# A change to a kernel

A Trainium2 kernel in raw Bass. Each change is traced through the code before it is run; then its result is given, and at the end why.

## The inputs

From the reference program:

~~~python
kernel_name = 'mk_sandwich_d1_jaxref_r2_b403cd'
_drawn_inputs = setup_inputs
def setup_inputs(seed: int=0):
    np.random.seed(seed)
    _w = jnp.asarray
    def _L0_attn_setup():
        import jax, jax.numpy as jnp
        import numpy as np
        H = 16
        W = 64
        NEG = -1000000000.0
        def _neighborhood(t, nb):
            tp = jnp.pad(t, ((0, 0), (W, W), (0, 0), (0, 0)))
            idx = jnp.arange(nb)[:, None] * W + jnp.arange(3 * W)[None, :]
            return tp[:, idx]
        key = jax.random.key(seed)
        k0, k1, k2 = jax.random.split(key, 3)
        B, N, C = (2, 2048, 512)
        x = jax.random.normal(k0, (B, N, C), dtype=jnp.float32)
        w_qkv = jax.random.normal(k1, (C, 3 * C), dtype=jnp.float32) * 0.02
        w_out = jax.random.normal(k2, (C, C), dtype=jnp.float32) * 0.02
        b_out = jnp.zeros((C,), dtype=jnp.float32)
        return {'x': x, 'w_qkv': w_qkv, 'w_out': w_out, 'b_out': b_out}
    _L0_attn_in = _L0_attn_setup()
    def _L0_ffn_setup():
        import jax, jax.numpy as jnp
        import numpy as np
        B, N, D = (4, 1024, 512)
        SPARSITY = 0.01
        key = jax.random.key(seed)
        k1, k2, k3 = jax.random.split(key, 3)
        x = jax.random.normal(k1, (B, N, D), dtype=jnp.float32)
        spatial = jax.random.normal(k2, (D, D), dtype=jnp.float32) * 0.02
        freq = jnp.fft.fft(spatial, axis=-1)
        k = int(D * SPARSITY)
        mag = jnp.abs(freq)
        kth = jax.lax.top_k(mag, k)[0][:, -1:]
        w_sparse = jnp.where(mag >= kth, freq, 0.0 + 0j)
        bias = jax.random.normal(k3, (D,), dtype=jnp.float32) * 0.01
        return {'x': x, 'w_freq_real': jnp.real(w_sparse).astype(jnp.float32), 'w_freq_imag': jnp.imag(w_sparse).astype(jnp.float32), 'bias': bias}
    _L0_ffn_in = _L0_ffn_setup()
    _d = {'L0_attn_x': _L0_attn_in['x'], 'L0_attn_w_qkv': _L0_attn_in['w_qkv'], 'L0_attn_w_out': _L0_attn_in['w_out'], 'L0_attn_b_out': _L0_attn_in['b_out'], 'L0_ffn_w_freq_real': _L0_ffn_in['w_freq_real'], 'L0_ffn_w_freq_imag': _L0_ffn_in['w_freq_imag'], 'L0_ffn_bias': _L0_ffn_in['bias']}
    _x0 = _d['L0_attn_x']
    _d['L0_attn_x'] = jax.random.normal(jax.random.fold_in(jax.random.key(seed), 1), (2, 8192, 512), dtype=_x0.dtype)
    del _x0
    return _d
def setup_inputs(seed=0):
    import zlib
    import numpy as np
    out = dict(_drawn_inputs(seed))
    spreads = {'L0_attn_b_out': (0.0, 0.1)}
    factors = {'L0_ffn_bias': 8.0}
    for name, (base, spread) in spreads.items():
        noise = np.random.default_rng([zlib.crc32(name.encode()), seed]).standard_normal(out[name].shape)
        drawn = base * np.exp(spread * noise) if base else spread * noise
        out[name] = jnp.asarray(drawn.astype(out[name].dtype))
    for name, factor in factors.items():
        out[name] = (out[name] * factor).astype(out[name].dtype)
    return out
~~~

## The kernel

This version passes the check below. Parts that the changes do not touch are left out, as marked.

~~~python
import numpy as np
import concourse.bass as bass
from concourse import mybir
from contextlib import ExitStack
F32 = mybir.dt.float32
F32R = mybir.dt.float32r
BF16 = mybir.dt.bfloat16
ACT = mybir.ActivationFunctionType
ALU = mybir.AluOpType
AX = mybir.AxisListType
P = 128
BATCH, SEQ, D = 2, 8192, 512
HEADS, WIN = 16, 64
DH = D // HEADS
SCALE = float(DH) ** -0.5
HALF = WIN // 2
TOK = BATCH * SEQ
KT = D // P
CHUNK = 512
NCHUNK = TOK // CHUNK
CPB = SEQ // CHUNK
TILES = CHUNK // P
SPAN = CHUNK + 2 * HALF
PSEQ = SEQ + 2 * HALF
NGLOB = SEQ // WIN
# ... lines 26 to 31 stand in the diff
    def banned(key, query):
        ok = (key - query >= 0) & (key - query <= WIN - 1)
        return np.where(ok, 0.0, NEG).astype(np.float32)
    part = np.arange(P)[:, None]
    return banned(np.arange(P + WIN)[None, :], part)
def dft():
    n = np.arange(D)
# ... lines 39 to 61 stand in the diff
        rstd = [sb(f"rstd{u}", [P, TILES], F32) for u in range(2)]
        mhalf = sb("mhalf_a", [P, TILES], F32)
        pt = [ctx.enter_context(nc.psum_tensor(f"pt{i}", [P, KT, P], F32)) for i in range(2)]
# ... lines 65 to 71 stand in the diff
        inited = sem("inited")
        held = sem("held")
        bn_done, aggr_done = sem("bn_done"), sem("aggr_done")
        ve_done, rstd_done = sem("ve_done"), sem("rstd_done")
# ... lines 76 to 83 stand in the diff
                eng.wait_ge(s, c * per + off)
        def chunks(eng, body, first):
            first()
            for c in range(2):
                body(c, c, 2)
            with eng.Fori(1, NCHUNK // 2 - 1) as pair:
                for u in range(2):
                    body(pair * 2 + u, u, 2)
            body(NCHUNK - 2, 0, 1)
            body(NCHUNK - 1, 1, 0)
# ... lines 94 to 113 stand in the diff
                            sp.dma_start(kd[:, at:at + HALF].rearrange("(a p) n -> p a n", p=P),
# ... lines 115 to 124 stand in the diff
                        sp.dma_start(xb[u][:], x_v[:, bass.ds((c + 2) * TILES, TILES), :]).then_inc(x_loaded[u], 16)
                    sp.wait_ge(ev_act, c * (NOUT + TILES) + NOUT + TILES)
                    sp.wait_ge(ev_dve, c * NOUT + NOUT)
                    pad_at = c * CHUNK + (c // CPB) * (PSEQ - SEQ) + HALF
                    for src, qd, kd in ((o_hi[u], q_hi_d, k_hi_d), (o_lo[u], q_lo_d, k_lo_d)):
                        sp.dma_start(qd.rearrange("(a p) n -> p a n", p=P)[:, :, bass.ds(c * CHUNK, CHUNK)],
                                     src[:, 0:KT, :].bitcast(F32)).then_inc(stored[u], 16)
                        sp.dma_start(kd.rearrange("(a p) n -> p a n", p=P)[:, :, bass.ds(pad_at, CHUNK)],
# ... lines 133 to 146 stand in the diff
                pool.memset(negs[:], NEG).then_inc(inited, 1)
                pool.memset(mhalf[:], -0.5).then_inc(inited, 1)
                pool.wait_ge(inited, 3)
                def rstds(c, u):
                    pool.wait_ge(aggr_done, c * TILES + TILES)
                    pool.sem_inc(held, 1)
                    pool.tensor_scalar(ve[u][:], mv[u][:, :, 1], EPS, None, ALU.add).then_inc(ve_done, 1)
                    pool.wait_ge(ve_done, c + 1)
                    pool.tensor_tensor(rstd[u][:], ve[u][:], mhalf[:], ALU.pow).then_inc(rstd_done, 1)
                def body(c, u, follow):
                    pool.wait_ge(ev_act, c * (NOUT + TILES) + NOUT)
                    pool.wait_ge(ev_dve, c * NOUT + NOUT)
                    for src, dst in ((o_hi[u], kg_hi), (o_lo[u], kg_lo)):
                        pool.tensor_copy(dst[:, :, bass.ds(c * (CHUNK // WIN), CHUNK // WIN)],
                                         src[:, KT:NOUT, ::WIN].bitcast(F32)).then_inc(kg_copied, 1)
                    if follow == 2:
                        rstds(c + 2, u)
# ... lines 164 to 173 stand in the diff
                        at_least(act, mm_done, NOUT + TILES, c, -(NOUT + TILES))
                    nc.scalar.activation(ht_hi[u][:, :, t * P:(t + 1) * P], pt[t % 2][:], ACT.Copy).then_inc(t_hi, 1)
                def body(c, u, follow):
                    if not isinstance(c, int) or c >= 2:
# ... lines 178 to 199 stand in the diff
                    nc.vector.bn_aggr(mv[u][:, t, :], bn[u][:, t, :]).then_inc(aggr_done, 1)
# ... lines 201 to 206 left out
                def t_evac(c, u, t):
                    dve.wait_ge(t_hi, c * TILES + t + 1)
                    if t == 0:
                        at_least(dve, mm_done, NOUT + TILES, c, -(NOUT + TILES))
# ... lines 211 to 223 stand in the diff
                            norm(c + 1, 1 - u, t)
                    if not isinstance(c, int) or c >= 2:
# ... lines 226 to 239 stand in the diff
                pe.wait_ge(ident_loaded, 16)
                def transposes(c, u, t):
# ... lines 242 to 245 left out
                    last.then_inc(t_done, 1)
                def body(c, u, follow):
# ... lines 248 to 253 stand in the diff
                            at_least(pe, ev_dve, NOUT, c, off * NOUT + p + 1)
# ... lines 255 to 266 left out
                        last.then_inc(mm_done, 1)
                        if follow and o % 3 == 1:
                            transposes(c + 1, 1 - u, o // 3)
# ... lines 270 to 305 stand in the diff
                            pe.wait_ge(ab_done, n - 3)
                        for k in range(KT):
                            nc.tensor.matmul(ps[n % 4][:], l0[:, k, a * P:(a + 1) * P], r0[:, k, :], start=k == 0, stop=False)
                            last = nc.tensor.matmul(ps[n % 4][:], l1[:, k, a * P:(a + 1) * P], r1[:, k, :], start=False, stop=k == KT - 1)
                        last.then_inc(mm_done, 1)
# ... lines 311 to 358 stand in the diff
        s_inv = sb("s_inv", [P, 2, CHUNK // DH], F32)
        r_loc, r_glob = sb("r_loc", [P, CHUNK], F32), sb("r_glob", [P, CHUNK], F32)
        o_loc = [sb(f"o_loc{u}", [P, CHUNK], F32) for u in range(2)]
# ... lines 362 to 387 stand in the diff
        y_stored = [sem(f"y_stored{i}") for i in range(TILES)]
# ... lines 389 to 401 left out
        rs_done = [sem(f"rsb_done{s}") for s in range(3)]
# ... lines 403 to 410 stand in the diff
                eng.wait_ge(s, n)
# ... lines 412 to 441 left out
        UNITS = [(*it, hp) for it in ORDER if it[0] in ("loc", "glob", "last", "mt", "tr") for hp in range(1 + (it[0] == "loc"))]
# ... lines 443 to 446 left out
        def max_banks(u):
            first, second = 2 * u % 3, (2 * u + 1) % 3
            return first, second, min(first, second), max(first, second)
# ... lines 450 to 473 stand in the diff
                    sp.dma_start(vw[g][:], v_d[pad_at:pad_at + CHUNK, cols].rearrange("(t p) d -> p t d", p=P)).then_inc(v_loaded[g], 16)
# ... lines 475 to 483 stand in the diff
                        at_least(sp, z_done, (s - 1) * TILES + i + 1)
                        row = s * CHUNK + i * P
                        sp.dma_start(xb[:, i, :], x.rearrange("b n d -> (b n) d")[row:row + P, :]).then_inc(x_loaded[i], 16)
                    if name == "pvgo" and s + GROUPS < STEPS:
                        sp.wait_ge(pvgo_done, s + 1)
# ... lines 489 to 495 stand in the diff
                                     yb[:, i, :]).then_inc(y_stored[i], 16)
                for it in ORDER:
                    item(*it)
                for i in range(TILES):
# ... lines 500 to 512 stand in the diff
                    pool.tensor_tensor(rs[k][:, i:i + 1], ve[k][:, i:i + 1], mhalf[:], ALU.pow).then_inc(rs_done[k], 1)
# ... lines 514 to 516 left out
                def item(name, s, i):
                    if name == "loc":
                        early, late = p_loc[:, i, :, WIN if i == 0 else 0:P], p_loc[:, i, :, WIN:MW]
                        pool.wait_ge(sc_exped, unit(s, "loc", i, 1) + 1)
                        pool.affine_select(early, early, [[0, 4], [1, WIN if i == 0 else P]], ALU.is_ge, 0.0,
                                           base=WIN - 1 if i == 0 else -1, channel_multiplier=-1).then_inc(early_cut, 1)
# ... lines 523 to 547 left out
                    if name == "za":
                        pool.wait_ge(ln_done[2], n)
                        pool.tensor_tensor(yb[:, i, :], yb[:, i, :], xb[:, i, :], ALU.add).then_inc(z_done, 1)
                for it in ORDER:
                    item(*it)
# ... lines 553 to 564 stand in the diff
                def item(name, s, i):
# ... lines 566 to 608 left out
                    if name == "tr":
# ... lines 610 to 612 left out
                        nc.scalar.activation(th[:, i % 2, :, :].rearrange("p k n -> p (k n)"), ps_sc[n % 2][:], ACT.Copy).then_inc(sc_exped, 1)
                    if name == "z":
                        norm(2, s, i, yb[:, i, :], yb[:, i, :])
                for it in ORDER:
# ... lines 617 to 628 stand in the diff
                    dve.wait_ge(bn_done[k], n)
                    nc.vector.bn_aggr(mv[k][:, i, :], bn[k][:, i, :]).then_inc(aggr_done[k], 1)
                    dve.wait_ge(aggr_done[k], n)
                    nc.vector.tensor_scalar(ve[k][:, i:i + 1], mv[k][:, i, 1:2], EPS, None, ALU.add).then_inc(ve_done[k], 1)
                def item(name, s, i):
# ... lines 634 to 651 left out
                    if name in ("rglob", "rloc"):
                        kind, dst = (1, r_glob) if name == "rglob" else (0, r_loc)
# ... lines 654 to 685 left out
                    if name == "ffna":
                        dve.wait_ge(ffn_mm, n)
                        nc.vector.tensor_tensor(yb[:, i, :], ps_misc[:], bf[:], ALU.add).then_inc(z_added, 1)
# ... lines 689 to 691 left out
                for it in ORDER:
# ... lines 693 to 702 stand in the diff
                    return bass.AP(local.tensor, local.offset, [*local.ap[:1], [SPAN - i * P, 2], [1, MW]])
                def bank_free(n):
                    at_least(pe, sc_exped, n - 1)
                    if n > 1 and UNITS[n - 2][0] == "tr":
                        _, c, i, _ = UNITS[n - 2]
# ... lines 708 to 714 left out
                def item(name, s, i):
                    g = s % GROUPS
                    if name == "max":
                        u = 8 * s + i
                        tile, pair = i // 2, i % 2
                        first, second, low, high = max_banks(u)
# ... lines 721 to 794 left out
                    if name in ("out", "ffn"):
# ... lines 796 to 798 left out
                        if name == "out":
                            pe.wait_ge(otl_done, (s + 1) * GROUPS)
                            a_hi, a_lo, w_hi, w_lo = ot_hi, ot_lo, wo_hi, wo_lo
                            pick = lambda t: t[:, k, tile * P:(tile + 1) * P]
                        else:
                            pe.wait_ge(tl_done, s * TILES + tile + 1)
                            a_hi, a_lo, w_hi, w_lo = th, tl, m_hi, m_lo
# ... lines 806 to 820 left out
def build(nc, x, w_qkv, w_out, b_out, w_real, w_imag, b_ffn, dft_d, mask_d, ident_d, out):
    dram = lambda n, shape: nc.dram_tensor(n, shape, F32, kind="Internal").ap()
    q_hi_d, q_lo_d = dram("q_hi_d", (D, TOK)), dram("q_lo_d", (D, TOK))
    k_hi_d, k_lo_d = dram("k_hi_d", (D, BATCH * PSEQ)), dram("k_lo_d", (D, BATCH * PSEQ))
# ... lines 825 to 837 stand in the diff
# ... lines 838 to 849 left out
~~~

## The check

Each version is built for the chip and then run in the instruction-level simulator with its race detector on. The run must end, and the outputs must be finite and agree with the reference within bounds. A version can fail by a data race, a semaphore race, a deadlock, NaN or inf, wrong values, a read of memory that it has not written, or a refusal by the build. The simulator fills memory that was never written with NaN and refuses most reads of bytes that still belong to an earlier tile.

## Change 1, to the kernel above

~~~diff
--- before.py
+++ after.py
@@ -26,6 +26,10 @@
 GROUPS = HEADS // 4
 ROWS_MAX = 3 * DH + 1
 ROWS_EXP = 3 * DH + 3
+KROW = SPAN + NGLOB
+PADS = 9 * BATCH
+CONST_MADE = 5 + 3 * GROUPS
+CONST_LOADS = 16 * (2 + 2 * GROUPS)
 NEG = -1e30
 EPS = 1e-5
 def masks():
@@ -39,23 +43,23 @@
     angle = 2.0 * np.pi * ((n[:, None] * n[None, :]) % D) / D
     c, s = np.cos(angle), np.sin(angle)
     return np.stack([c, s, c / D, -s / D]).astype(np.float32)
-def project_phase(nc, x, w_qkv, q_hi_d, q_lo_d, k_hi_d, k_lo_d, v_d, kg_hi_d, kg_lo_d, bias_d, ident_d):
+def project_phase(nc, x, w_qkv, q_hi_d, q_lo_d, k_hi_d, k_lo_d, v_d, kg_hi_d, kg_lo_d, bias_d, ident_d,
+                  xb, v0, qk0, ident, w_real, w_imag, dft_d, spec_loaded, stores):
     NOUT = 2 * KT
+    PIECES = 3 * KT
     with ExitStack() as ctx:
         sb = lambda n, s, d: ctx.enter_context(nc.sbuf_tensor(n, s, d))
         sem = lambda n: ctx.enter_context(nc.semaphore(n))
+        o_hi = [qk0, sb("o_hi1", [P, NOUT, CHUNK], F32R)]
+        o_lo = [sb(f"o_lo{u}", [P, NOUT, CHUNK], F32R) for u in range(2)]
+        o_v = [v0, sb("o_v1", [P, TILES, D], F32)]
+        kg_hi = sb("kg_hi", [P, KT, BATCH * NGLOB], F32R)
+        kg_lo = sb("kg_lo", [P, KT, BATCH * NGLOB], F32R)
+        ht_hi = [sb(f"ht_hi{u}", [P, KT, CHUNK], F32R) for u in range(2)]
+        ht_lo = [sb(f"ht_lo{u}", [P, KT, CHUNK], F32R) for u in range(2)]
         w_hi = sb("w_hi", [P, KT, 3 * D], F32R)
         w_lo = sb("w_lo", [P, KT, 3 * D], F32R)
-        w_raw = sb("w_raw", [P, 2, D], F32)
-        xb = [sb(f"xb{u}", [P, TILES, D], F32) for u in range(2)]
-        ht_hi = [sb(f"ht_hi{u}", [P, KT, CHUNK], F32R) for u in range(2)]
-        ht_lo = [sb(f"ht_lo{u}", [P, KT, CHUNK], F32R) for u in range(2)]
-        o_hi = [sb(f"o_hi{u}", [P, NOUT, CHUNK], F32R) for u in range(2)]
-        o_lo = [sb(f"o_lo{u}", [P, NOUT, CHUNK], F32R) for u in range(2)]
-        o_v = [sb(f"o_v{u}", [P, TILES, D], F32) for u in range(2)]
-        kg_hi = sb("kg_hi", [P, KT, BATCH * NGLOB], F32R)
-        kg_lo = sb("kg_lo", [P, KT, BATCH * NGLOB], F32R)
-        ident = sb("ident_a", [P, P], F32)
+        w_raw = o_v[1]
         bn = [sb(f"bn{u}", [P, TILES, 6], F32) for u in range(2)]
         mv = [sb(f"mv{u}", [P, TILES, 2], F32) for u in range(2)]
         ve = [sb(f"ve{u}", [P, TILES], F32) for u in range(2)]
@@ -65,7 +69,8 @@
         po = [ctx.enter_context(nc.psum_tensor(f"po{i}", [P, D], F32)) for i in range(6)]
         zero = sb("zero", [P, D], F32)
         negs = sb("negs", [1, HALF], F32)
-        raw_loaded = [sem(f"raw_loaded{i}") for i in range(2)]
+        raw_loaded = [sem(f"raw_loaded{i}") for i in range(TILES)]
+        first_loaded = [sem(f"first_loaded{t}") for t in range(TILES)]
         w_hi_done, w_lo_done = sem("w_hi_done"), sem("w_lo_done")
         ident_loaded = sem("ident_loaded")
         x_loaded = [sem(f"x_loaded{u}") for u in range(2)]
@@ -76,8 +81,8 @@
         xn_done = sem("xn_done")
         t_done, t_hi, t_lo = sem("t_done"), sem("t_hi"), sem("t_lo")
         mm_done, ev_act, ev_dve = sem("mm_done"), sem("ev_act"), sem("ev_dve")
-        stored = [sem(f"stored{u}") for u in range(2)]
-        kg_copied, kg_stored, pads = sem("kg_copied"), sem("kg_stored"), sem("pads")
+        stored, kg_stored, pads = stores
+        kg_copied = sem("kg_copied")
         x_v = x.rearrange("b (n p) d -> p (b n) d", p=P)
         def at_least(eng, s, per, c, off):
             if not isinstance(c, int) or per * c + off > 0:
@@ -94,20 +99,23 @@
         with nc.Block() as block:
             @block.sync
             def _(sp):
-                for n in range(3 * KT):
-                    if n >= 2:
-                        sp.wait_ge(w_hi_done, n - 1)
-                        sp.wait_ge(w_lo_done, n - 1)
-                    if n == 1:
+                def piece(n):
+                    if n >= TILES:
+                        sp.wait_ge(w_hi_done, n - TILES + 1)
+                        sp.wait_ge(w_lo_done, n - TILES + 1)
+                    part, kt = n // KT, n % KT
+                    sp.dma_start(w_raw[:, n % TILES, :],
+                                 w_qkv[kt * P:(kt + 1) * P, part * D:(part + 1) * D]).then_inc(raw_loaded[n % TILES], 16)
+                for t in range(TILES):
+                    sp.dma_start(xb[0][:, t, :], x_v[:, t, :]).then_inc(first_loaded[t], 16)
+                    if t == 0:
                         sp.dma_start(ident[:], ident_d).then_inc(ident_loaded, 16)
-                    if n == 2:
-                        for u in range(2):
-                            sp.dma_start(xb[u][:], x_v[:, u * TILES:(u + 1) * TILES, :]).then_inc(x_loaded[u], 16)
-                    kt, part = n // 3, n % 3
-                    sp.dma_start(w_raw[:, n % 2, :],
-                                 w_qkv[kt * P:(kt + 1) * P, part * D:(part + 1) * D]).then_inc(raw_loaded[n % 2], 16)
+                for n in range(TILES):
+                    piece(n)
+                sp.dma_start(xb[1][:], x_v[:, TILES:2 * TILES, :]).then_inc(x_loaded[1], 16)
+                for n in range(TILES, PIECES):
+                    piece(n)
                 sp.wait_ge(inited, 3)
-                n_pads = 0
                 for b in range(BATCH):
                     for at in (b * PSEQ, b * PSEQ + HALF + SEQ):
                         for kd in (k_hi_d, k_lo_d):
@@ -115,10 +123,8 @@
                                          zero[:, 0:KT * HALF].rearrange("p (a n) -> p a n", a=KT)).then_inc(pads, 16)
                         sp.dma_start(v_d[at:at + HALF, :], zero[0:HALF, :]).then_inc(pads, 16)
                         sp.dma_start(bias_d[:, at:at + HALF], negs[:, :]).then_inc(pads, 16)
-                        n_pads += 4
                     sp.dma_start(bias_d[:, b * PSEQ + HALF:b * PSEQ + HALF + SEQ].rearrange("o (p n) -> (o p) n", p=P),
                                  zero[:, 0:SEQ // P]).then_inc(pads, 16)
-                    n_pads += 1
                 def body(c, u, follow):
                     if follow == 2:
                         sp.wait_ge(t_done, c * TILES + TILES)
@@ -133,14 +139,24 @@
                                      src[:, KT:NOUT, :].bitcast(F32)).then_inc(stored[u], 16)
                     sp.dma_start(v_d[bass.ds(pad_at, CHUNK), :].rearrange("(t p) d -> p t d", p=P),
                                  o_v[u][:]).then_inc(stored[u], 16)
-                chunks(sp, body, lambda: None)
+                def load_spectral():
+                    rows = lambda src: src.rearrange("(a p) n -> p a n", p=P)
+                    sp.wait_ge(t_done, NCHUNK * TILES)
+                    sp.dma_start(xb[0][:], rows(w_real)).then_inc(spec_loaded, 16)
+                    sp.dma_start(xb[1][:], rows(w_imag)).then_inc(spec_loaded, 16)
+                    sp.wait_ge(stored[0], 16 * 5 * NCHUNK // 2)
+                    sp.wait_ge(kg_copied, 2 * NCHUNK - 2)
+                    sp.dma_start(v0[:], rows(dft_d[0])).then_inc(spec_loaded, 16)
+                    for k in range(2):
+                        sp.dma_start(qk0[:, k * KT:(k + 1) * KT, :].bitcast(F32), rows(dft_d[1 + k])).then_inc(spec_loaded, 16)
+                def body_or_last(c, u, follow):
+                    if follow == 0:
+                        load_spectral()
+                    body(c, u, follow)
+                chunks(sp, body_or_last, lambda: None)
                 sp.wait_ge(kg_copied, 2 * NCHUNK)
                 sp.dma_start(kg_hi_d.rearrange("(a p) n -> p a n", p=P), kg_hi[:].bitcast(F32)).then_inc(kg_stored, 16)
                 sp.dma_start(kg_lo_d.rearrange("(a p) n -> p a n", p=P), kg_lo[:].bitcast(F32)).then_inc(kg_stored, 16)
-                sp.wait_ge(kg_stored, 32)
-                sp.wait_ge(pads, 16 * n_pads)
-                for u in range(2):
-                    sp.wait_ge(stored[u], 16 * 5 * NCHUNK // 2)
             @block.gpsimd
             def _(pool):
                 pool.memset(zero[:], 0.0).then_inc(inited, 1)
@@ -164,10 +180,10 @@
                 chunks(pool, body, lambda: [rstds(u, u) for u in range(2)])
             @block.scalar
             def _(act):
-                for n in range(3 * KT):
-                    kt, part = n // 3, n % 3
-                    act.wait_ge(raw_loaded[n % 2], 16 * (n // 2 + 1))
-                    nc.scalar.activation(w_hi[:, kt, part * D:(part + 1) * D], w_raw[:, n % 2, :], ACT.Copy).then_inc(w_hi_done, 1)
+                def piece(n):
+                    part, kt = n // KT, n % KT
+                    act.wait_ge(raw_loaded[n % TILES], 16 * (n // TILES + 1))
+                    nc.scalar.activation(w_hi[:, kt, part * D:(part + 1) * D], w_raw[:, n % TILES, :], ACT.Copy).then_inc(w_hi_done, 1)
                 def t_evac(c, u, t):
                     act.wait_ge(t_done, c * TILES + t + 1)
                     if t == 0:
@@ -178,22 +194,33 @@
                         act.wait_ge(stored[u], (c // 2) * 80)
                         act.wait_ge(kg_copied, c * 2 - 2)
                     for o in range(NOUT + TILES):
+                        if follow and o % 3 == 2:
+                            t_evac(c + 1, 1 - u, o // 3)
                         act.wait_ge(mm_done, c * (NOUT + TILES) + o + 1)
                         dst = o_hi[u][:, o, :] if o < NOUT else o_v[u][:, o - NOUT, :]
                         nc.scalar.activation(dst, po[o % 6][:], ACT.Copy).then_inc(ev_act, 1)
-                        if follow and o % 3 == 2:
-                            t_evac(c + 1, 1 - u, o // 3)
-                chunks(act, body, lambda: [t_evac(0, 0, t) for t in range(TILES)])
+                        if isinstance(c, int) and c == 0 and o < KT:
+                            piece(2 * KT + o)
+                def first():
+                    for n in range(KT):
+                        piece(n)
+                    for t in range(TILES):
+                        t_evac(0, 0, t)
+                    for n in range(KT, 2 * KT):
+                        piece(n)
+                chunks(act, body, first)
             @block.vector
             def _(dve):
-                for n in range(3 * KT):
-                    kt, part = n // 3, n % 3
+                def piece(n):
+                    part, kt = n // KT, n % KT
                     dve.wait_ge(w_hi_done, n + 1)
-                    nc.vector.tensor_tensor(w_lo[:, kt, part * D:(part + 1) * D], w_raw[:, n % 2, :],
+                    nc.vector.tensor_tensor(w_lo[:, kt, part * D:(part + 1) * D], w_raw[:, n % TILES, :],
                                             w_hi[:, kt, part * D:(part + 1) * D].bitcast(F32), ALU.subtract).then_inc(w_lo_done, 1)
                 def stats(c, u, t):
-                    if t == 0:
-                        dve.wait_ge(x_loaded[u], (c // 2) * 16 + 16)
+                    if isinstance(c, int) and c == 0:
+                        dve.wait_ge(first_loaded[t], 16)
+                    elif t == 0:
+                        dve.wait_ge(x_loaded[u], (c // 2) * 16 + 16 * u)
                     nc.vector.bn_stats(bn[u][:, t, :], xb[u][:, t, :]).then_inc(bn_done, 1)
                     dve.wait_ge(bn_done, c * TILES + t + 1)
                     dve.sem_inc(held, 1)
@@ -211,13 +238,18 @@
                     nc.vector.tensor_tensor(ht_lo[u][:, :, t * P:(t + 1) * P], pt[t % 2][:],
                                             ht_hi[u][:, :, t * P:(t + 1) * P].bitcast(F32), ALU.subtract).then_inc(t_lo, 1)
                 def first():
-                    for u in range(2):
-                        for t in range(TILES):
-                            stats(u, u, t)
+                    for t in range(TILES):
+                        stats(0, 0, t)
                     for t in range(TILES):
                         norm(0, 0, t)
+                    for n in range(KT):
+                        piece(n)
                     for t in range(TILES):
                         t_evac(0, 0, t)
+                    for n in range(KT, 2 * KT):
+                        piece(n)
+                    for t in range(TILES):
+                        stats(1, 1, t)
                 def body(c, u, follow):
                     if follow:
                         for t in range(TILES):
@@ -226,14 +258,16 @@
                         dve.wait_ge(stored[u], (c // 2) * 80)
                         dve.wait_ge(kg_copied, c * 2 - 2)
                     for o in range(NOUT + TILES):
+                        if follow and o % 3 == 2:
+                            t_evac(c + 1, 1 - u, o // 3)
                         if o < NOUT:
                             dve.wait_ge(ev_act, c * (NOUT + TILES) + o + 1)
                             nc.vector.tensor_tensor(o_lo[u][:, o, :], po[o % 6][:], o_hi[u][:, o, :].bitcast(F32),
                                                     ALU.subtract).then_inc(ev_dve, 1)
+                        if isinstance(c, int) and c == 0 and o < KT:
+                            piece(2 * KT + o)
                         if follow == 2 and o >= NOUT:
                             stats(c + 2, u, o - NOUT)
-                        if follow and o % 3 == 2:
-                            t_evac(c + 1, 1 - u, o // 3)
                 chunks(dve, body, first)
             @block.tensor
             def _(pe):
@@ -248,6 +282,8 @@
                     pe.wait_ge(t_hi, c * TILES + TILES)
                     pe.wait_ge(t_lo, c * TILES + TILES)
                     for o in range(NOUT + TILES):
+                        if isinstance(c, int) and c == 0 and o % KT == 0:
+                            pe.wait_ge(w_lo_done, o + KT)
                         p = (o - 6) % (NOUT + TILES)
                         off = 0 if o >= 6 else -1
                         if p < NOUT:
@@ -270,36 +306,91 @@
                 def first():
                     for t in range(TILES):
                         transposes(0, 0, t)
-                    pe.wait_ge(w_lo_done, 3 * KT)
                 chunks(pe, body, first)
-def spectral_phase(nc, w_real, w_imag, dft_d, w_out, m_hi, m_lo, wo_hi, wo_lo):
+class Stacks:
+    def __init__(self, nc, ctx, ident, dram):
+        sb = lambda n, s, d: ctx.enter_context(nc.sbuf_tensor(n, s, d))
+        sem = lambda n: ctx.enter_context(nc.semaphore(n))
+        self.dram = dram
+        self.qs = [sb(f"qs{g}", [P, 4, CHUNK], F32R) for g in range(GROUPS)]
+        self.ks_flat = [sb(f"ks{g}", [P, 4 * KROW + WIN], F32R) for g in range(GROUPS)]
+        self.ks = [k[:, 0:4 * KROW].rearrange("p (h n) -> p h n", h=4) for k in self.ks_flat]
+        self.ones = sb("ones", [P, 2, DH], F32)
+        self.mask = sb("mask", [P, P + WIN], BF16)
+        self.ident, self.ident_b = ident, sb("ident_b", [P, P], BF16)
+        self.bo, self.bf = sb("bo", [P, D], F32), sb("bf", [P, D], F32)
+        self.mhalf = sb("mhalf_b", [P, 1], F32)
+        self.const_made, self.const_loaded = sem("const_made"), sem("const_loaded")
+        self.mask_cast, self.ident_cast = sem("mask_cast"), sem("ident_cast")
+        self.st_loaded = [sem(f"st_loaded{g}") for g in range(GROUPS)]
+    def load(self, sp, c, g):
+        q_hi_d, q_lo_d, k_hi_d, k_lo_d, kg_hi_d, kg_lo_d, bias_d = self.dram
+        qs, ks, done = self.qs[g], self.ks[g], self.st_loaded[g]
+        pad_at = c * CHUNK + (c // CPB) * (PSEQ - SEQ)
+        glob_at = (c // CPB) * NGLOB
+        rows = slice(g * P, (g + 1) * P)
+        for r, (qd, kd, gd) in enumerate(((q_hi_d, k_hi_d, kg_hi_d), (q_hi_d, k_lo_d, kg_lo_d), (q_lo_d, k_hi_d, kg_hi_d))):
+            dst = slice(r * DH, (r + 1) * DH)
+            sp.dma_start(qs[dst, :, :].bitcast(F32),
+                         qd[rows, :].rearrange("(h p) n -> p h n", p=DH)[:, :, c * CHUNK:(c + 1) * CHUNK]).then_inc(done, 16)
+            sp.dma_start(ks[dst, :, 0:SPAN].bitcast(F32),
+                         kd[rows, :].rearrange("(h p) n -> p h n", p=DH)[:, :, pad_at:pad_at + SPAN]).then_inc(done, 16)
+            sp.dma_start(ks[dst, :, SPAN:KROW].bitcast(F32),
+                         gd[rows, :].rearrange("(h p) n -> p h n", p=DH)[:, :, glob_at:glob_at + NGLOB]).then_inc(done, 16)
+        sp.dma_start(ks[3 * DH:ROWS_MAX, :, 0:SPAN].bitcast(F32),
+                     bias_d[:, pad_at:pad_at + SPAN].rearrange("o (a n) -> o a n", a=1).to_broadcast([1, 4, SPAN])).then_inc(done, 16)
+def spectral_phase(nc, dft_d, w_out, b_out, b_ffn, ident_d, mask_d, m_hi, m_lo, wo_hi, wo_lo,
+                   xb, v0, qk0, spec_loaded, stores, stacks):
     with ExitStack() as ctx:
         sb = lambda n, s, d: ctx.enter_context(nc.sbuf_tensor(n, s, d))
         sem = lambda n: ctx.enter_context(nc.semaphore(n))
-        wr, wi, wo = (sb(n, [P, KT, D], F32) for n in ("wr", "wi", "wo_raw"))
-        tr = [sb(f"dft{i}", [P, KT, D], F32) for i in range(4)]
+        wr, wi = xb
+        tr = [v0[:], qk0[:, 0:KT, :].bitcast(F32), qk0[:, KT:2 * KT, :].bitcast(F32), sb("dft3", [P, KT, D], F32)[:]]
+        wo = sb("wo_raw", [P, KT, D], F32)
         nwr = sb("nwr", [P, KT, D], F32)
         at, bt = sb("at", [P, KT, D], F32), sb("bt", [P, KT, D], F32)
+        one_row = sb("one_row", [1, SPAN], F32)
         ps = [ctx.enter_context(nc.psum_tensor(f"pm{i}", [P, D], F32)) for i in range(4)]
-        first_loaded, loaded, neg_done, mm_done, ab_done = sem("s_first"), sem("s_loaded"), sem("s_neg"), sem("s_mm"), sem("s_ab")
-        hi_done, lo_done = sem("s_hi"), sem("s_lo")
+        loaded, neg_done, mm_done, ab_done = sem("s_loaded"), sem("s_neg"), sem("s_mm"), sem("s_ab")
+        hi_done, lo_done, row_made = sem("s_hi"), sem("s_lo"), sem("s_row")
+        stored, kg_stored, pads = stores
+        qs, ks, ks_flat = stacks.qs, stacks.ks, stacks.ks_flat
+        def wait_stores(eng):
+            eng.wait_ge(kg_stored, 32)
+            for u in range(2):
+                eng.wait_ge(stored[u], 16 * 5 * NCHUNK // 2)
         with nc.Block() as block:
             @block.sync
             def _(sp):
                 rows = lambda src: src.rearrange("(a p) n -> p a n", p=P)
-                for src, dst in ((w_real, wr), (dft_d[0], tr[0]), (w_imag, wi), (dft_d[1], tr[1])):
-                    sp.dma_start(dst[:], rows(src)).then_inc(first_loaded, 16)
-                for src, dst in ((dft_d[2], tr[2]), (dft_d[3], tr[3]), (w_out, wo)):
-                    sp.dma_start(dst[:], rows(src)).then_inc(loaded, 16)
+                for src, dst in ((dft_d[3], tr[3]), (w_out, wo[:])):
+                    sp.dma_start(dst, rows(src)).then_inc(loaded, 16)
+                for src, dst in ((b_out, stacks.bo), (b_ffn, stacks.bf)):
+                    sp.dma_start(dst[:], src.rearrange("(o n) -> o n", o=1).to_broadcast([P, D])).then_inc(stacks.const_loaded, 16)
+                wait_stores(sp)
+                sp.wait_ge(pads, 16 * PADS)
+                sp.wait_ge(stacks.const_made, CONST_MADE)
+                for g in range(GROUPS):
+                    stacks.load(sp, 0, g)
+            @block.gpsimd
+            def _(pool):
+                pool.dma_start(stacks.mask[:], mask_d).then_inc(stacks.mask_cast, 16)
+                pool.dma_start(stacks.ident_b[:], ident_d).then_inc(stacks.ident_cast, 16)
+                pool.memset(one_row[:], 1.0).then_inc(row_made, 1)
+                for a, half in ((0, slice(0, DH // 2)), (1, slice(DH // 2, DH))):
+                    pool.memset(stacks.ones[:, a, half], 1.0).then_inc(stacks.const_made, 1)
+                    pool.memset(stacks.ones[:, 1 - a, half], 0.0).then_inc(stacks.const_made, 1)
+                pool.memset(stacks.mhalf[:], -0.5).then_inc(stacks.const_made, 1)
             @block.tensor
             def _(pe):
-                pe.wait_ge(first_loaded, 16 * 4)
-                pe.wait_ge(neg_done, 1)
+                pe.wait_ge(spec_loaded, 16 * 5)
                 steps = [(wr, tr[0], wi, tr[1]), (wi, tr[0], nwr, tr[1]), (at, tr[2], bt, tr[3])]
                 n = 0
                 for l0, r0, l1, r1 in steps:
+                    if l1 is nwr:
+                        pe.wait_ge(neg_done, 1)
                     if l0 is at:
-                        pe.wait_ge(loaded, 16 * 3)
+                        pe.wait_ge(loaded, 16 * 2)
                         pe.wait_ge(ab_done, 2 * KT)
                     for a in range(KT):
                         if 4 <= n < 2 * KT:
@@ -311,48 +402,55 @@
                         n += 1
             @block.scalar
             def _(act):
-                act.wait_ge(loaded, 16 * 3)
+                act.wait_ge(loaded, 16 * 2)
+                wait_stores(act)
                 for k in range(KT):
                     nc.scalar.activation(wo_hi[:, k, :], wo[:, k, :], ACT.Copy).then_inc(hi_done, 1)
+                act.wait_ge(row_made, 1)
+                act.wait_ge(stacks.const_made, CONST_MADE)
+                for g in range(GROUPS):
+                    act.dma_start(ks[g][ROWS_MAX:ROWS_MAX + 1, :, 0:SPAN].bitcast(F32),
+                                  one_row[:].rearrange("o (a n) -> o a n", a=1).to_broadcast([1, 4, SPAN])).then_inc(stacks.const_loaded, 16)
+                    act.dma_start(ks[g][ROWS_MAX + 1:ROWS_EXP, :, SPAN:KROW].bitcast(F32),
+                                  one_row[:, 0:4 * NGLOB].rearrange("o (h n) -> o h n", h=4)).then_inc(stacks.const_loaded, 16)
                 for a in range(KT):
                     act.wait_ge(mm_done, 2 * KT + a + 1)
                     nc.scalar.activation(m_hi[:, a, :], ps[a][:], ACT.Copy).then_inc(hi_done, 1)
             @block.vector
             def _(dve):
-                dve.wait_ge(first_loaded, 16 * 4)
+                dve.wait_ge(spec_loaded, 16 * 5)
                 nc.vector.tensor_scalar(nwr[:], wr[:], -1.0, None, ALU.mult).then_inc(neg_done, 1)
+                for g in range(GROUPS):
+                    nc.vector.memset(ks_flat[g][3 * DH:ROWS_EXP, 0:4 * KROW].bitcast(F32), 0.0).then_inc(stacks.const_made, 1)
+                    nc.vector.memset(ks_flat[g][0:ROWS_MAX, 4 * KROW:4 * KROW + WIN].bitcast(F32), 0.0).then_inc(stacks.const_made, 1)
                 for n in range(2 * KT):
                     dve.wait_ge(mm_done, n + 1)
                     nc.vector.tensor_copy((at if n < KT else bt)[:, n % KT, :], ps[n % 4][:]).then_inc(ab_done, 1)
+                    if n == 3:
+                        wait_stores(dve)
+                        for g in range(GROUPS):
+                            nc.vector.memset(qs[g][3 * DH:ROWS_EXP, :, :].bitcast(F32), 1.0).then_inc(stacks.const_made, 1)
                 for k in range(KT):
                     dve.wait_ge(hi_done, k + 1)
                     nc.vector.tensor_tensor(wo_lo[:, k, :], wo[:, k, :], wo_hi[:, k, :].bitcast(F32), ALU.subtract).then_inc(lo_done, 1)
                 for a in range(KT):
                     dve.wait_ge(hi_done, KT + a + 1)
                     nc.vector.tensor_tensor(m_lo[:, a, :], ps[a][:], m_hi[:, a, :].bitcast(F32), ALU.subtract).then_inc(lo_done, 1)
-def attention_phase(nc, x, b_out, b_ffn, q_hi_d, q_lo_d, k_hi_d, k_lo_d, v_d, kg_hi_d, kg_lo_d, bias_d,
-                    ident_d, mask_d, m_hi, m_lo, wo_hi, wo_lo, out):
+def attention_phase(nc, x, v_d, m_hi, m_lo, wo_hi, wo_lo, xb, yb, p_glob, qk0, stacks, out):
     with ExitStack() as ctx:
         sb = lambda n, s, d: ctx.enter_context(nc.sbuf_tensor(n, s, d))
         pb = lambda n, s: ctx.enter_context(nc.psum_tensor(n, s, F32))
         sem = lambda n: ctx.enter_context(nc.semaphore(n))
         MW = P + WIN
-        KROW = SPAN + NGLOB
         HALF_Q = DH // 2
-        qs = [sb(f"qs{g}", [P, 4, CHUNK], F32R) for g in range(GROUPS)]
-        ks_flat = [sb(f"ks{g}", [P, 4 * KROW + WIN], F32R) for g in range(GROUPS)]
-        ks = [k[:, 0:4 * KROW].rearrange("p (h n) -> p h n", h=4) for k in ks_flat]
+        qs, ks, ks_flat, st_loaded = stacks.qs, stacks.ks, stacks.ks_flat, stacks.st_loaded
+        ones, mask, ident, ident_b, bo, bf, mhalf = (stacks.ones, stacks.mask, stacks.ident, stacks.ident_b,
+                                                     stacks.bo, stacks.bf, stacks.mhalf)
+        p_loc = qk0[:].rearrange("p a n -> p (a n)")[:, 0:16 * MW].bitcast(F32).rearrange("p (i h n) -> p i h n", i=4, h=4)
         vw = [sb(f"vw{g}", [P, 4, P], F32) for g in range(GROUPS)]
         vl = [sb(f"vl{g}", [WIN, P], F32) for g in range(GROUPS)]
         vg = [sb(f"vg{g}", [P, P], F32) for g in range(GROUPS)]
-        p_loc = sb("p_loc", [P, 4, 4, MW], F32)
         p_last = sb("p_last", [WIN, 4, WIN], F32)
-        p_glob = sb("p_glob", [P, 4, CHUNK], F32)
-        ones = sb("ones", [P, 2, DH], F32)
-        mask = sb("mask", [P, MW], BF16)
-        ident = sb("ident", [P, P], F32)
-        ident_b = sb("ident_b", [P, P], BF16)
-        one_row = p_glob[0:1, 0:2, :].rearrange("p j n -> p (j n)")[:, 0:SPAN]
         mx = [sb(f"mx{u}", [P, TILES, 2, 4], F32) for u in range(2)]
         mt = sb("mt", [8, CHUNK], F32R)
         s_t = sb("s_t", [P, CHUNK], F32)
@@ -362,26 +460,18 @@
         o_glob = sb("o_glob", [P, CHUNK], F32)
         ot_hi = sb("ot_hi", [P, KT, CHUNK], F32R)
         ot_lo = sb("ot_lo", [P, KT, CHUNK], F32R)
-        xb = sb("x_res", [P, TILES, D], F32)
-        yb = sb("y_buf", [P, TILES, D], F32)
         th = sb("th", [P, 2, KT, P], F32R)
         tl = sb("tl", [P, 2, KT, P], F32R)
-        bo = sb("bo", [P, D], F32)
-        bf = sb("bf", [P, D], F32)
         bn = [sb(f"bnb{s}", [P, TILES, 6], F32) for s in range(3)]
         mv = [sb(f"mvb{s}", [P, TILES, 2], F32) for s in range(3)]
         ve = [sb(f"veb{s}", [P, TILES], F32) for s in range(3)]
         rs = [sb(f"rsb{s}", [P, TILES], F32) for s in range(3)]
         nm = [sb(f"nmb{s}", [P, TILES], F32) for s in range(3)]
-        mhalf = sb("mhalf_b", [P, 1], F32)
         ps_max = pb("ps_max", [P, 3, 512])
         ps_sc = [pb(f"ps_sc{b}", [P, 512]) for b in range(2)]
         ps_misc = pb("ps_misc", [P, 512])
         ps_o = pb("ps_o", [P, 512])
         ps_s = pb("ps_s", [P, 512])
-        mask_cast, ident_cast = sem("mask_cast"), sem("ident_cast")
-        const_loaded, const_made = sem("const_loaded"), sem("const_made")
-        st_loaded = [sem(f"st_loaded{g}") for g in range(GROUPS)]
         v_loaded = [sem(f"v_loaded{g}") for g in range(GROUPS)]
         m_loaded = [sem(f"m_loaded{g}") for g in range(GROUPS)]
         x_loaded = [sem(f"xr_loaded{i}") for i in range(TILES)]
@@ -403,8 +493,6 @@
         nm_done = [sem(f"nmb_done{s}") for s in range(3)]
         ln_done = [sem(f"lnb_done{s}") for s in range(3)]
         x1_done, z_done = sem("x1_done"), sem("z_done")
-        CONST_MADE = 6 + 3 * GROUPS
-        CONST_LOADS = 16 * (3 + 2 * GROUPS)
         STEPS = NCHUNK * GROUPS
         def at_least(eng, s, n):
             if n > 0:
@@ -450,24 +538,6 @@
         with nc.Block() as block:
             @block.sync
             def _(sp):
-                sp.dma_start(ident[:], ident_d).then_inc(const_loaded, 16)
-                sp.dma_start(bo[:], b_out.rearrange("(o n) -> o n", o=1).to_broadcast([P, D])).then_inc(const_loaded, 16)
-                sp.dma_start(bf[:], b_ffn.rearrange("(o n) -> o n", o=1).to_broadcast([P, D])).then_inc(const_loaded, 16)
-                def load_stack(c, g):
-                    pad_at = c * CHUNK + (c // CPB) * (PSEQ - SEQ)
-                    glob_at = (c // CPB) * NGLOB
-                    rows = slice(g * P, (g + 1) * P)
-                    for r, (qd, kd, gd) in enumerate(((q_hi_d, k_hi_d, kg_hi_d), (q_hi_d, k_lo_d, kg_lo_d),
-                                                      (q_lo_d, k_hi_d, kg_hi_d))):
-                        dst = slice(r * DH, (r + 1) * DH)
-                        sp.dma_start(qs[g][dst, :, :].bitcast(F32),
-                                     qd[rows, :].rearrange("(h p) n -> p h n", p=DH)[:, :, c * CHUNK:(c + 1) * CHUNK]).then_inc(st_loaded[g], 16)
-                        sp.dma_start(ks[g][dst, :, 0:SPAN].bitcast(F32),
-                                     kd[rows, :].rearrange("(h p) n -> p h n", p=DH)[:, :, pad_at:pad_at + SPAN]).then_inc(st_loaded[g], 16)
-                        sp.dma_start(ks[g][dst, :, SPAN:KROW].bitcast(F32),
-                                     gd[rows, :].rearrange("(h p) n -> p h n", p=DH)[:, :, glob_at:glob_at + NGLOB]).then_inc(st_loaded[g], 16)
-                    sp.dma_start(ks[g][3 * DH:ROWS_MAX, :, 0:SPAN].bitcast(F32),
-                                 bias_d[:, pad_at:pad_at + SPAN].rearrange("o (a n) -> o a n", a=1).to_broadcast([1, 4, SPAN])).then_inc(st_loaded[g], 16)
                 def load_values(c, g):
                     pad_at = c * CHUNK + (c // CPB) * (PSEQ - SEQ)
                     cols = slice(g * P, (g + 1) * P)
@@ -475,9 +545,7 @@
                     sp.dma_start(vl[g][:], v_d[pad_at + CHUNK:pad_at + CHUNK + WIN, cols]).then_inc(v_loaded[g], 16)
                     at = (c // CPB) * PSEQ + HALF
                     sp.dma_start(vg[g][:], v_d[at:at + SEQ, cols].rearrange("(t w) d -> t w d", w=WIN)[:, 0, :]).then_inc(v_loaded[g], 16)
-                sp.wait_ge(const_made, CONST_MADE)
                 for g in range(GROUPS):
-                    load_stack(0, g)
                     load_values(0, g)
                 def item(name, s, i):
                     if name == "x":
@@ -489,7 +557,7 @@
                         load_values(s // GROUPS + 1, s % GROUPS)
                     if name == "glob" and i == 3 and s + GROUPS < STEPS:
                         sp.wait_ge(sc_scored, unit(s, "glob", 3) + 1)
-                        load_stack(s // GROUPS + 1, s % GROUPS)
+                        stacks.load(sp, s // GROUPS + 1, s % GROUPS)
                     if name == "za":
                         sp.wait_ge(z_done, s * TILES + i + 1)
                         sp.dma_start(out.rearrange("b n d -> (b n) d")[s * CHUNK + i * P:s * CHUNK + (i + 1) * P, :],
@@ -500,13 +568,6 @@
                     sp.wait_ge(y_stored[i], 16 * NCHUNK)
             @block.gpsimd
             def _(pool):
-                for a, half in ((0, slice(0, HALF_Q)), (1, slice(HALF_Q, DH))):
-                    pool.memset(ones[:, a, half], 1.0).then_inc(const_made, 1)
-                    pool.memset(ones[:, 1 - a, half], 0.0).then_inc(const_made, 1)
-                pool.memset(mhalf[:], -0.5).then_inc(const_made, 1)
-                pool.dma_start(mask[:], mask_d).then_inc(mask_cast, 16)
-                pool.dma_start(ident_b[:], ident_d).then_inc(ident_cast, 16)
-                pool.wait_ge(const_made, CONST_MADE)
                 def rstd(k, c, i):
                     n = c * TILES + i + 1
                     pool.wait_ge(ve_done[k], n)
@@ -553,12 +614,6 @@
             @block.scalar
             def _(act):
                 nc.scalar.preload_act_table_set("natural_log_exp_and_others")
-                act.wait_ge(const_made, CONST_MADE)
-                for g in range(GROUPS):
-                    act.dma_start(ks[g][ROWS_MAX:ROWS_MAX + 1, :, 0:SPAN].bitcast(F32),
-                                  one_row.rearrange("o (a n) -> o a n", a=1).to_broadcast([1, 4, SPAN])).then_inc(const_loaded, 16)
-                    act.dma_start(ks[g][ROWS_MAX + 1:ROWS_EXP, :, SPAN:KROW].bitcast(F32),
-                                  one_row[:, 0:4 * NGLOB].rearrange("o (h n) -> o h n", h=4)).then_inc(const_loaded, 16)
                 def norm(k, c, i, dst, src):
                     act.wait_ge(nm_done[k], c * TILES + i + 1)
                     nc.scalar.activation(dst, src, ACT.Identity, scale=rs[k][:, i:i + 1], bias=nm[k][:, i:i + 1]).then_inc(ln_done[k], 1)
@@ -617,12 +672,7 @@
                     item(*it)
             @block.vector
             def _(dve):
-                nc.vector.memset(one_row, 1.0).then_inc(const_made, 1)
-                for g in range(GROUPS):
-                    nc.vector.memset(qs[g][3 * DH:ROWS_EXP, :, :].bitcast(F32), 1.0).then_inc(const_made, 1)
-                    nc.vector.memset(ks_flat[g][3 * DH:ROWS_EXP, 0:4 * KROW].bitcast(F32), 0.0).then_inc(const_made, 1)
-                    nc.vector.memset(ks_flat[g][0:ROWS_MAX, 4 * KROW:4 * KROW + WIN].bitcast(F32), 0.0).then_inc(const_made, 1)
-                dve.wait_ge(const_loaded, CONST_LOADS)
+                dve.wait_ge(stacks.const_loaded, CONST_LOADS)
                 def stats(k, c, i, src):
                     n = c * TILES + i + 1
                     nc.vector.bn_stats(bn[k][:, i, :], src).then_inc(bn_done[k], 1)
@@ -693,10 +743,10 @@
                     item(*it)
             @block.tensor
             def _(pe):
-                pe.wait_ge(const_loaded, CONST_LOADS)
-                pe.wait_ge(mask_cast, 16)
-                pe.wait_ge(ident_cast, 16)
-                pe.wait_ge(const_made, CONST_MADE)
+                pe.wait_ge(stacks.const_loaded, CONST_LOADS)
+                pe.wait_ge(stacks.mask_cast, 16)
+                pe.wait_ge(stacks.ident_cast, 16)
+                pe.wait_ge(stacks.const_made, CONST_MADE)
                 def both_keys(g, h, i):
                     at = h * KROW + i * P
                     local = ks_flat[g][0:ROWS_MAX, at:at + MW]
@@ -825,13 +875,22 @@
     v_d = dram("v_d", (BATCH * PSEQ, D))
     kg_hi_d, kg_lo_d = dram("kg_hi_d", (D, BATCH * NGLOB)), dram("kg_lo_d", (D, BATCH * NGLOB))
     bias_d = dram("bias_d", (1, BATCH * PSEQ))
-    project_phase(nc, x, w_qkv, q_hi_d, q_lo_d, k_hi_d, k_lo_d, v_d, kg_hi_d, kg_lo_d, bias_d, ident_d)
     with ExitStack() as ctx:
-        m_hi, m_lo, wo_hi, wo_lo = (ctx.enter_context(nc.sbuf_tensor(n, [P, KT, D], F32R))
-                                    for n in ("m_hi", "m_lo", "wo_hi", "wo_lo"))
-        spectral_phase(nc, w_real, w_imag, dft_d, w_out, m_hi, m_lo, wo_hi, wo_lo)
-        attention_phase(nc, x, b_out, b_ffn, q_hi_d, q_lo_d, k_hi_d, k_lo_d, v_d, kg_hi_d, kg_lo_d, bias_d,
-                        ident_d, mask_d, m_hi, m_lo, wo_hi, wo_lo, out)
+        sb = lambda n, s, d: ctx.enter_context(nc.sbuf_tensor(n, s, d))
+        sem = lambda n: ctx.enter_context(nc.semaphore(n))
+        xb = [sb(f"xb{u}", [P, TILES, D], F32) for u in range(2)]
+        v0 = sb("v0", [P, TILES, D], F32)
+        qk0 = sb("qk0", [P, 2 * KT, CHUNK], F32R)
+        ident = sb("ident", [P, P], F32)
+        spec_loaded = sem("spec_loaded")
+        stores = [sem(f"stored{u}") for u in range(2)], sem("kg_stored"), sem("pads")
+        project_phase(nc, x, w_qkv, q_hi_d, q_lo_d, k_hi_d, k_lo_d, v_d, kg_hi_d, kg_lo_d, bias_d, ident_d,
+                      xb, v0, qk0, ident, w_real, w_imag, dft_d, spec_loaded, stores)
+        m_hi, m_lo, wo_hi, wo_lo = (sb(n, [P, KT, D], F32R) for n in ("m_hi", "m_lo", "wo_hi", "wo_lo"))
+        stacks = Stacks(nc, ctx, ident, (q_hi_d, q_lo_d, k_hi_d, k_lo_d, kg_hi_d, kg_lo_d, bias_d))
+        spectral_phase(nc, dft_d, w_out, b_out, b_ffn, ident_d, mask_d, m_hi, m_lo, wo_hi, wo_lo,
+                       xb, v0, qk0, spec_loaded, stores, stacks)
+        attention_phase(nc, x, v_d, m_hi, m_lo, wo_hi, wo_lo, xb[0], xb[1], v0, qk0, stacks, out)
 _INS = ['L0_attn_x', 'L0_attn_w_qkv', 'L0_attn_w_out', 'L0_attn_b_out', 'L0_ffn_w_freq_real', 'L0_ffn_w_freq_imag', 'L0_ffn_bias']
 def kernel(**inputs):
     import concourse.bacc as bacc
~~~

### Trace

1. Hunks in order.
- Constants: KROW, PADS, CONST_MADE, CONST_LOADS.
- `project_phase`: `xb`, `v0`, `qk0`, `ident` and the store semaphores come from `build`. `w_raw = o_v[1]` has four slots, with weight pieces in part-major order.
- sp: per-tile first loads, `load_spectral`, and the end waits on `kg_stored`, `pads` and `stored` removed.
- act, dve, pe: `piece` interleaved, `t_evac` moved ahead of the evacuation.
- `Stacks`: holds qs, ks, the constants and `load`.
- `spectral_phase`: tr in v0/qk0, `wait_stores`, constants and stack loads.
- `attention_phase`: aliases p_loc=qk0, p_glob=v0, xb, yb.
- `build`: the new buffers.

2. Can startup deadlock? sp issues four x tiles and pieces 0-3; `piece(4)` waits for w_hi_done and w_lo_done >= 1. act runs pieces 0-3 with no wait on the others. dve runs stats(0), norm(0) (pool's `rstds(0,0)` needs aggr_done 4), then pieces 0-3, t_evac, pieces 4-7, stats(1). `piece(11)` needs counts of 8, reached in `first`. Pool's `rstds(1,1)` needs aggr_done 8, given by dve before its body. Closed.

3. Weight order: pe waits at o=0, 4, 8 for w_lo_done 4, 8, 12. Part-major pieces 0-3 hold the q columns, 4-7 k, 8-11 v. Pieces 8-11 run after evacuations o=0..3 of chunk 0, and pe needs ev_dve only of o-6, so no cycle forms. raw_loaded slot o needs 48 for its third piece. Chunk 1 writes o_v[1] after pe passed w_lo_done 12, so w_raw is dead by then.

4. `t_evac` before evacuation: at o=2 act waits for t_done 5, from the transposes after pe's o=1. pe does not need evacuation o=2 until o=8. At o=11 it uses the transposes issued after o=10. Closed. The x_loaded counts: c=2 waits 16, c=1 waits 16, c=3 waits 32; all match.

5. `load_spectral` runs before body 31. xb loads wait for t_done 128, the last transpose of chunk 31, issued during chunk 30. v0 and qk0 wait for stored[0] >= 16·5·16 = 1280, all even chunks, and kg_copied >= 62, chunks 0..30. Body 30 on sp had waited for ev_act and ev_dve of that chunk. Closed.

6. Counts. PADS: per batch 2·(2+1+1)+1 = 9, times 2 is 18. CONST_MADE: pool 5, dve 8 ks memsets plus 4 qs memsets, 17 = 5+12. CONST_LOADS: bo, bf and 8 act DMAs, 160. act waits const_made before m_hi; dve's qs memsets need only mm_done 4 and stores. pe's third step waits ab_done 8, which dve reaches alone. No cycle.

7. Space, attention, in bytes. Base: 3·8192+16384+512 = 41472. m and wo 32768, qs 32768, ks 4·11520 = 46080, small constants with bo and bf about 5024: 116640. Then vw 8192, vl 2048, vg 2048, p_last 1024, mx 256, mt 2048, s_t 2048, s_inv 128, r 4096, o_loc 4096, o_glob 2048, ot 16384, th and tl 8192, norms about 670: about 169920. Total about 211392, against about 212992 for the 208 KiB that the Trainium skill's SBUF page calls usable. It fits narrowly.

8. Removed end waits: which freed buffers still have DMA readers? With allocation in the order of the code, offsets after the base in project are: o_hi1 0, o_lo 16384, o_v1 49152, kg 57344, ht 65536, w_hi 98304, w_lo 122880 to 147456. bn, mv, ve, rstd and mhalf follow, so `zero` starts near 147800 and ends near 149850, and `negs` is just after.

9. The later phases at those offsets: m 0-16384, wo_hi/wo_lo to 32768, qs to 65536, ks to 111616, constants to about 116640, dft3 to 124832, wo_raw to 133024, nwr to 141216, `at` to 149408, `bt` to 157600, then one_row. wo_hi and m writes follow `wait_stores(act)`. qs memsets follow `wait_stores(dve)`, and qs loads follow sp's waits. ks, constants, dft3, wo_raw and nwr lie on ht and w, read only by engines whose semaphores the project consumed. Closed for these.

10. `at` and `bt`: at[:,3,:] covers 147360-149408, which lies on `zero`; bt[:,0,:] covers 149408-151456, on the tail of `zero` and on `negs`. Padding of a few dozen bytes does not separate them. The readers of `zero` and `negs` are the pad DMAs: `zero[:, 0:KT * HALF]...then_inc(pads, 16)`, `zero[0:HALF, :]`, `zero[:, 0:SEQ // P]`, and `negs[:, :]`. The writer is dve: `nc.vector.tensor_copy((at if n < KT else bt)[:, n % KT, :], ...)` at n=3 and n=4.

11. Does any wait order them? The only printed wait on pads is now `sp.wait_ge(pads, 16 * PADS)` in the spectral sync stream, and sp tells dve nothing after it within the block. `wait_stores` covers kg_stored and stored but not pads, and on dve it stands after the n=3 copy. dve's earlier waits are spec_loaded, mm_done and the like. A phase-end barrier would order engine instructions, but the printed code no longer makes sp wait for these DMAs there. Before, sp waited for `16 * n_pads` at the end.

12. Could later DMAs on the same queue order it? spec_loaded comes from sp DMAs issued much later. The DMA page says completion is not FIFO per issuing engine, and names the completion semaphore as the ordering a kernel has. It also says that, within one queue of one SDMA engine, an earlier descriptor has finished reading when a later one completes. So on silicon, later 16-engine loads make real corruption very unlikely. The pad DMAs were issued in the first chunks, so in time they are long done. A detector that goes by semaphores sees no edge, though; one that credits queue order would pass it.

13. one_row: act's DMAs read it, and its bytes (157600-159904) become ot_lo. dve and pe wait `CONST_LOADS` first, so any ot_lo write follows. load_values writes vw, vl and vg over dft3 and wo_raw, which finished computation consumed. Its v_d reads follow sp's stored and pads waits. p_loc uses 3072 of 4096 columns of qk0. Closed.

14. Forecast: deadlock, counts, values and space close. The remaining fault is dve's overwrite of `zero` and `negs` through `at` and `bt`, with the pad DMAs' reads never awaited on any path to dve. The values would come out right, so it would appear as a reported data race. The doubt is whether the detector credits DMA queue order and whether the phase boundary waits for DMAs.

Verdict before the run: it fails with a data race (chance of passing: 36 in 100).

### Result

The version passed the check. It also gave the right result on a Trainium2 chip.

## Why change 1 passed

A near version failed with a data race:

~~~text
RaceCondition: Serialization hazard (Pool instruction with Q7 core 6 writing SBUF partitions 96-111 then Pool instruction with Q7 core 0 writing SBUF partitions 96-111): the earlier instruction is Pool instruction #144 and engine Pool is only synchronized with Pool instructions through #136 when the current instruction issues; two Q7 cores both reading, or both writing, the same 16 SBUF partitions at the same time can corrupt data and hang the Pool engine (seen on trn2 hardware). Make the Pool engine wait for the earlier instruction's completion before it issues the current one.
Earlier instruction:
[cut]
~~~

From that version to this one:

~~~diff
--- before.py
+++ after.py
@@ -382,9 +382,4 @@
                     pool.memset(stacks.ones[:, 1 - a, half], 0.0).then_inc(stacks.const_made, 1)
                 pool.memset(stacks.mhalf[:], -0.5).then_inc(stacks.const_made, 1)
-                wait_stores(pool)
-                for g in range(GROUPS):
-                    pool.memset(ks_flat[g][3 * DH:ROWS_EXP, 0:4 * KROW].bitcast(F32), 0.0).then_inc(stacks.const_made, 1)
-                    pool.memset(ks_flat[g][0:ROWS_MAX, 4 * KROW:4 * KROW + WIN].bitcast(F32), 0.0).then_inc(stacks.const_made, 1)
-                    pool.memset(qs[g][3 * DH:ROWS_EXP, :, :].bitcast(F32), 1.0).then_inc(stacks.const_made, 1)
             @block.tensor
             def _(pe):
@@ -426,7 +421,14 @@
                 dve.wait_ge(spec_loaded, 16 * 5)
                 nc.vector.tensor_scalar(nwr[:], wr[:], -1.0, None, ALU.mult).then_inc(neg_done, 1)
+                for g in range(GROUPS):
+                    nc.vector.memset(ks_flat[g][3 * DH:ROWS_EXP, 0:4 * KROW].bitcast(F32), 0.0).then_inc(stacks.const_made, 1)
+                    nc.vector.memset(ks_flat[g][0:ROWS_MAX, 4 * KROW:4 * KROW + WIN].bitcast(F32), 0.0).then_inc(stacks.const_made, 1)
                 for n in range(2 * KT):
                     dve.wait_ge(mm_done, n + 1)
                     nc.vector.tensor_copy((at if n < KT else bt)[:, n % KT, :], ps[n % 4][:]).then_inc(ab_done, 1)
+                    if n == 3:
+                        wait_stores(dve)
+                        for g in range(GROUPS):
+                            nc.vector.memset(qs[g][3 * DH:ROWS_EXP, :, :].bitcast(F32), 1.0).then_inc(stacks.const_made, 1)
                 for k in range(KT):
                     dve.wait_ge(hi_done, k + 1)
~~~

The easiest place to break is the Pool stream of `spectral_phase`. The message counts the cores from an operand's start partition (core 0 writes 96-111), and by its rule two Q7 cores must not write the same 16 partitions at once. The next Pool instruction is not held back by the previous one, as the Trainium skill's GPSIMD page also says.

The near version put memsets starting at `3 * DH` = 96 on Pool. Core 0 of such a memset writes partitions 96-111. In a full-height memset starting at 0, such as `pool.memset(stacks.mhalf[:], -0.5)`, core 6 writes them. `wait_stores(pool)` waits on stores, not on a Pool instruction. The detail is cut, so the pair is not named: likely `mhalf` then the first `ks_flat` memset. The `ks_flat[g][0:ROWS_MAX, ...]` memset (97 rows, so core 6 again) before the `qs` memset is exposed in the same way.

Here those memsets are `nc.vector.memset(...)`, which use no Q7 cores. Pool keeps `one_row`, `ones` and `mhalf`, all starting at partition 0, so each core stays on its own partitions. The move also needs dve ordered: the `qs` memsets follow `wait_stores(dve)`, and all twelve still raise `const_made`, so `CONST_MADE` stays 5 + 12 = 17.

The trace in hindsight. Steps 11 and 14 went wrong. Step 11 held that no wait on dve covers the reads of `zero` and `negs`. But dve first runs `dve.wait_ge(spec_loaded, 16 * 5)`. Those loads are issued on sp after the pad DMAs and span 128 partitions, hence all 16 engines. The DMA page says that on one queue of one engine a completed later descriptor means an earlier one has finished reading, and the pads only read these buffers. Step 12 cited this and left open whether the detector credits it; step 14 then held the reads "never awaited on any path to dve", which this wait contradicts, and forecast a race. The pass shows no race was reported; whether the checker credits this order, the block end or another placement is not shown. The overlap itself rests on assumed allocation in code order; its arithmetic recounts correctly. The passing version has those lines.

Step 6 counted Pool's five `const_made` memsets, but no step compared start partitions on Pool, where the near version broke.

To carry over. When memsets move between Pool and the Vector engine, compare the start partitions of unsynchronized neighbouring Pool instructions. When a wait on DMA reads is dropped, check whether a later load on the same queue, over all the engines, is awaited before the overwrite.
